# Moving the second-layer bias of the gated block from a TensorE matmul to a ScalarE write into PSUM, with the loads and scratch tensors that go with it

A Trainium2 kernel in raw Bass, reviewed for correctness before it was run.

## The reference

~~~python
import numpy as np
import jax
import jax.numpy as jnp
def _softmax(x, axis=-1):
    return jax.nn.softmax(x, axis=axis)
def _gelu(x):
    return jax.nn.gelu(x, approximate=True)
def _silu(x):
    return jax.nn.silu(x)
def _sigmoid(x):
    return jax.nn.sigmoid(x)
def _layernorm(x, axis=-1, eps=1e-05):
    m = jnp.mean(x, axis=axis, keepdims=True)
    v = jnp.var(x, axis=axis, keepdims=True)
    return (x - m) / jnp.sqrt(v + eps)
def _scatter_add(tgt, idx, src, axis=0):
    return tgt.at[idx].add(src)
def _segment_sum(src, seg, n):
    return jax.ops.segment_sum(src, seg, n)
kernel_name = 'mk_gnn_preln_d2_gnn_r64_890c57'
def setup_inputs(seed: int=0):
    np.random.seed(seed)
    _w = jnp.asarray
    def _rec_inputs():
        import jax
        import jax.numpy as jnp
        _gk = jax.random.key(seed)
        x = -0.0003713 + 1 * jax.random.normal(jax.random.fold_in(_gk, 1), (50000, 256), jnp.float32)
        src = jax.random.randint(jax.random.fold_in(_gk, 2), (25000,), 0, 50000, jnp.int32)
        dst = jax.random.randint(jax.random.fold_in(_gk, 3), (25000,), 0, 50000, jnp.int32)
        _o = jnp.argsort(dst, stable=True)
        src = src[_o]
        dst = dst[_o]
        edge_attr_17 = jax.random.uniform(jax.random.fold_in(_gk, 11), (25000, 17), jnp.float32, 0.0, 1)
        return (x, src, dst, edge_attr_17)
    x, src, dst, edge_attr_17 = _rec_inputs()
    def _L0_gnn_setup():
        import jax, jax.numpy as jnp
        import numpy as np
        N, E = (50000, 12500)
        D_IN = 256
        D_HID = 128
        D_RAW = 16
        LN_EPS = 1e-05
        def _glorot(key, shape):
            fan_in, fan_out = (shape[0], shape[1])
            lim = float(np.sqrt(6.0 / (fan_in + fan_out)))
            return jax.random.uniform(key, shape, jnp.float32, -lim, lim)
        key = jax.random.key(seed)
        ks = jax.random.split(key, 12)
        x = jax.random.normal(ks[0], (N, D_IN), jnp.float32)
        edge_index = jax.random.randint(ks[1], (2, E), 0, N, jnp.int64)
        edge_attr = jax.random.uniform(ks[2], (E, 1 + D_RAW), jnp.float32)
        return {'x': x, 'edge_index': edge_index, 'edge_attr': edge_attr, 'ew1': _glorot(ks[3], (D_RAW, D_HID)), 'eb1': jnp.zeros((D_HID,), jnp.float32), 'ew2': _glorot(ks[4], (D_HID, D_HID)), 'eb2': jnp.zeros((D_HID,), jnp.float32), 'lew': _glorot(ks[5], (D_HID, D_IN)), 'leb': jnp.zeros((D_IN,), jnp.float32), 'w1': _glorot(ks[6], (D_IN, D_IN)), 'b1': jnp.zeros((D_IN,), jnp.float32), 'ln_g': jnp.ones((D_IN,), jnp.float32), 'ln_b': jnp.zeros((D_IN,), jnp.float32), 'w2': _glorot(ks[7], (D_IN, D_IN)), 'b2': jnp.zeros((D_IN,), jnp.float32)}
    _L0_gnn_all = _L0_gnn_setup()
    _L0_gnn_in = {k: v for k, v in _L0_gnn_all.items() if k in ('ew1', 'eb1', 'ew2', 'eb2', 'lew', 'leb', 'w1', 'b1', 'ln_g', 'ln_b', 'w2', 'b2')}
    del _L0_gnn_all
    def _L1_gnn_setup():
        import jax, jax.numpy as jnp
        import numpy as np
        N = 50000
        E = 25000
        D = 256
        H = 256
        EPS = 1e-05
        def _gnn_layer(x, row, col, W, b, g, beta):
            n = x.shape[0]
            neigh = x[col]
            agg = jax.ops.segment_sum(neigh, row, num_segments=n)
            deg = jax.ops.segment_sum(jnp.ones((row.shape[0],), x.dtype), row, num_segments=n)
            deg = jnp.maximum(deg, 1.0)[:, None]
            h = (x + agg / deg) @ W.T + b
            mu = jnp.mean(h, axis=-1, keepdims=True)
            var = jnp.mean(jnp.square(h - mu), axis=-1, keepdims=True)
            hn = (h - mu) * jax.lax.rsqrt(var + EPS) * g + beta
            return jax.nn.silu(hn)
        key = jax.random.key(seed)
        ks = jax.random.split(key, 12)
        x = jax.random.normal(ks[0], (N, D), dtype=jnp.float32)
        edge_index = jax.random.randint(ks[1], (2, E), 0, N, dtype=jnp.int32)
        s0 = 1.0 / np.sqrt(D)
        s1 = 1.0 / np.sqrt(H)
        W0 = jax.random.uniform(ks[2], (H, D), jnp.float32, -s0, s0)
        b0 = jax.random.uniform(ks[3], (H,), jnp.float32, -s0, s0)
        g0 = jnp.ones((H,), jnp.float32)
        beta0 = jnp.zeros((H,), jnp.float32)
        W1 = jax.random.uniform(ks[4], (H, H), jnp.float32, -s1, s1)
        b1 = jax.random.uniform(ks[5], (H,), jnp.float32, -s1, s1)
        g1 = jnp.ones((H,), jnp.float32)
        beta1 = jnp.zeros((H,), jnp.float32)
        return {'x': x, 'edge_index': edge_index, 'W0': W0, 'b0': b0, 'g0': g0, 'beta0': beta0, 'W1': W1, 'b1': b1, 'g1': g1, 'beta1': beta1}
    _L1_gnn_all = _L1_gnn_setup()
    _L1_gnn_in = {k: v for k, v in _L1_gnn_all.items() if k in ('W0', 'b0', 'g0', 'beta0', 'W1', 'b1', 'g1', 'beta1')}
    del _L1_gnn_all
    return {'x': x, 'src': src, 'dst': dst, 'edge_attr_17': edge_attr_17, 'L0_gnn_ew1': _L0_gnn_in['ew1'], 'L0_gnn_eb1': _L0_gnn_in['eb1'], 'L0_gnn_ew2': _L0_gnn_in['ew2'], 'L0_gnn_eb2': _L0_gnn_in['eb2'], 'L0_gnn_lew': _L0_gnn_in['lew'], 'L0_gnn_leb': _L0_gnn_in['leb'], 'L0_gnn_w1': _L0_gnn_in['w1'], 'L0_gnn_b1': _L0_gnn_in['b1'], 'L0_gnn_ln_g': _L0_gnn_in['ln_g'], 'L0_gnn_ln_b': _L0_gnn_in['ln_b'], 'L0_gnn_w2': _L0_gnn_in['w2'], 'L0_gnn_b2': _L0_gnn_in['b2'], 'L1_gnn_W0': _L1_gnn_in['W0'], 'L1_gnn_b0': _L1_gnn_in['b0'], 'L1_gnn_g0': _L1_gnn_in['g0'], 'L1_gnn_beta0': _L1_gnn_in['beta0'], 'L1_gnn_W1': _L1_gnn_in['W1'], 'L1_gnn_b1': _L1_gnn_in['b1'], 'L1_gnn_g1': _L1_gnn_in['g1'], 'L1_gnn_beta1': _L1_gnn_in['beta1']}
def reference(x, src, dst, edge_attr_17, L0_gnn_ew1, L0_gnn_eb1, L0_gnn_ew2, L0_gnn_eb2, L0_gnn_lew, L0_gnn_leb, L0_gnn_w1, L0_gnn_b1, L0_gnn_ln_g, L0_gnn_ln_b, L0_gnn_w2, L0_gnn_b2, L1_gnn_W0, L1_gnn_b0, L1_gnn_g0, L1_gnn_beta0, L1_gnn_W1, L1_gnn_b1, L1_gnn_g1, L1_gnn_beta1):
    import jax
    import jax.numpy as jnp
    def _L0_gnn_ref(x, edge_index, edge_attr, ew1, eb1, ew2, eb2, lew, leb, w1, b1, ln_g, ln_b, w2, b2):
        import jax, jax.numpy as jnp
        import numpy as np
        N, E = (50000, 12500)
        D_IN = 256
        D_HID = 128
        D_RAW = 16
        LN_EPS = 1e-05
        def _glorot(key, shape):
            fan_in, fan_out = (shape[0], shape[1])
            lim = float(np.sqrt(6.0 / (fan_in + fan_out)))
            return jax.random.uniform(key, shape, jnp.float32, -lim, lim)
        src, dst = (edge_index[0], edge_index[1])
        polarity = jnp.clip(edge_attr[:, 0:1], 0.0, 1.0)
        raw = edge_attr[:, 1:]
        e = jax.nn.relu(raw @ ew1 + eb1) @ ew2 + eb2
        gated = e * (polarity + 0.01)
        edge_emb = gated @ lew + leb
        msg = jax.nn.relu(x[src] + edge_emb)
        aggr = jax.ops.segment_sum(msg, dst, num_segments=x.shape[0])
        h = x + aggr
        h1 = h @ w1 + b1
        mu = jnp.mean(h1, axis=-1, keepdims=True)
        var = jnp.mean(jnp.square(h1 - mu), axis=-1, keepdims=True)
        h1 = (h1 - mu) * jax.lax.rsqrt(var + LN_EPS) * ln_g + ln_b
        return jax.nn.relu(h1) @ w2 + b2
    def _L1_gnn_ref(x, edge_index, W0, b0, g0, beta0, W1, b1, g1, beta1):
        import jax, jax.numpy as jnp
        import numpy as np
        N = 50000
        E = 25000
        D = 256
        H = 256
        EPS = 1e-05
        def _gnn_layer(x, row, col, W, b, g, beta):
            n = x.shape[0]
            neigh = x[col]
            agg = jax.ops.segment_sum(neigh, row, num_segments=n)
            deg = jax.ops.segment_sum(jnp.ones((row.shape[0],), x.dtype), row, num_segments=n)
            deg = jnp.maximum(deg, 1.0)[:, None]
            h = (x + agg / deg) @ W.T + b
            mu = jnp.mean(h, axis=-1, keepdims=True)
            var = jnp.mean(jnp.square(h - mu), axis=-1, keepdims=True)
            hn = (h - mu) * jax.lax.rsqrt(var + EPS) * g + beta
            return jax.nn.silu(hn)
        row, col = (edge_index[0], edge_index[1])
        x = _gnn_layer(x, row, col, W0, b0, g0, beta0)
        x = _gnn_layer(x, row, col, W1, b1, g1, beta1)
        return x
    edge_index = jnp.stack([src, dst])
    h = jnp.maximum(_layernorm(x, axis=-1), 0.0)
    x = x + _L0_gnn_ref(h, edge_index, edge_attr_17, L0_gnn_ew1, L0_gnn_eb1, L0_gnn_ew2, L0_gnn_eb2, L0_gnn_lew, L0_gnn_leb, L0_gnn_w1, L0_gnn_b1, L0_gnn_ln_g, L0_gnn_ln_b, L0_gnn_w2, L0_gnn_b2)
    h = jnp.maximum(_layernorm(x, axis=-1), 0.0)
    x = x + _L1_gnn_ref(h, edge_index, L1_gnn_W0, L1_gnn_b0, L1_gnn_g0, L1_gnn_beta0, L1_gnn_W1, L1_gnn_b1, L1_gnn_g1, L1_gnn_beta1)
    return x
_drawn_inputs = setup_inputs
def setup_inputs(seed=0):
    import zlib
    import numpy as np
    out = dict(_drawn_inputs(seed))
    spreads = {'L0_gnn_eb1': (0.0, 0.757),
     'L0_gnn_eb2': (0.0, 0.606),
     'L0_gnn_leb': (0.0, 0.304),
     'L0_gnn_b1': (0.0, 0.1),
     'L0_gnn_ln_g': (1.0, 0.2),
     'L0_gnn_ln_b': (0.0, 0.1),
     'L0_gnn_b2': (0.0, 0.1),
     'L1_gnn_g0': (1.0, 0.2),
     'L1_gnn_beta0': (0.0, 0.1),
     'L1_gnn_g1': (1.0, 0.2),
     'L1_gnn_beta1': (0.0, 0.1)}
    factors = {'edge_attr_17': 3.644}
    for name, (base, spread) in spreads.items():
        noise = np.random.default_rng([zlib.crc32(name.encode()), seed]).standard_normal(out[name].shape)
        drawn = base * np.exp(spread * noise) if base else spread * noise
        out[name] = jnp.asarray(drawn.astype(out[name].dtype))
    for name, factor in factors.items():
        out[name] = (out[name] * factor).astype(out[name].dtype)
    return out
~~~

## The kernel before

This version passed the check below.

Parts that the change does not touch are left out, as marked.

~~~python
import concourse.bass as bass
from concourse import mybir
from contextlib import ExitStack
P = 128
D = 256
RAW = 16
EPS = 1e-5
NO_LANE = 512
SC = 10
NO_ROW = 1 << 20
NO_NODE = 1 << 23
F32 = mybir.dt.float32
BF16 = mybir.dt.bfloat16
I32 = mybir.dt.int32
ALU = mybir.AluOpType
ACT = mybir.ActivationFunctionType
def run_steps(eng, count, unroll, stages):
    stages = [(*stage, count)[:3] for stage in stages]
    deepest = max(lag for lag, _, _ in stages)
    first = deepest + unroll
    rounds = max(0, (count - 1 - first) // unroll)
    if rounds < 2:
# ... lines 23 to 35 left out
class Phase(ExitStack):
# ... lines 37 to 40 left out
    def sem(self, name):
        self.semaphores.append(self.nc.alloc_semaphore(name))
# ... lines 43 to 52 left out
def program(nc, x, src, dst, attr, ew1, eb1, ew2, eb2, lew, leb, w1, b1, ln_g, ln_b, w2, b2,
            wt0, bb0, g0, beta0, wt1, bb1, g1, beta1, out):
    N = x.shape[0]
    E = src.shape[0]
    EC = -(-E // P)
    LAST = E - (P - 1) * EC
    assert 0 < LAST <= EC and EC % 4 == 0
    PAIRS = -(-N // 256)
    assert PAIRS > 8
    assert EC == PAIRS
    TAIL = (N - (PAIRS - 1) * 256) // 2
    assert N % 2 == 0
    NT = 2 * PAIRS
    MR = P * EC
    rows = nc.dram_tensor("rows", (MR + 2 * N, D), F32, kind="Internal").ap()
    msg_rows, h2_rows, y_rows = rows[0:MR, :], rows[MR:MR + N, :], rows[MR + N:, :]
    x1_rows = nc.dram_tensor("x1_rows", (N, D), F32, kind="Internal").ap()
    slots = {side: nc.dram_tensor(f"slots_{side}", (P * NT, 2), I32, kind="Internal").ap()
             for side in ("dst", "src")}
    whole = ExitStack()
    with whole:
        def keep(name, shape, dt):
            return whole.enter_context(nc.sbuf_tensor(name, shape, dt))
        iota = keep("iota", [P, max(NT, P)], F32)
        ident = keep("ident", [P, P], F32)
        ones16 = keep("ones16", [P, P], BF16)
        eps = keep("eps", [P, 1], F32)
        w_sb = {n: keep(n + "_sb", [P, 2, D], F32) for n in ("w1", "w2", "wt0", "wt1")}
        bias3 = {n: keep(n + "_3", [P, D], BF16) for n in ("b1", "b2", "bb0", "bb1")}
        lng_sb = keep("lng_sb", [P, 2], F32)
        lnb_sb = keep("lnb_sb", [P, 2], F32)
        wide = {n: keep(n + "_wide", [P, (2 if n[0] == "g" else 1) * D], F32) for n in ("g0", "beta0", "g1", "beta1")}
        lane_of = {side: keep(f"lane_of_{side}", [P, NT], F32) for side in ("dst", "src")}
        row_of = {side: keep(f"row_of_{side}", [P, NT], I32) for side in ("dst", "src")}
        rdeg = keep("rdeg", [P, NT], F32)
        tile = {side: keep(f"tile_{side}", [P, EC], F32) for side in ("dst", "src")}
        before = keep("before", [P, P], BF16)
        rest = keep("rest", [P, P], BF16)
        banks = [whole.enter_context(nc.psum_tensor(f"bank{n}", [P, 512], F32)) for n in range(8)]
        counted = banks[7]
        crowd = dict(
            key={side: keep(f"key_{side}", [P, EC], F32) for side in ("dst", "src")},
            entry={side: keep(f"entry_{side}", [P, EC, 2], I32) for side in ("dst", "src")},
            count={side: keep(f"crowded_{side}", [P, 1], I32) for side in ("dst", "src")},
            tiles={side: nc.dram_tensor(f"crowded_tiles_{side}", (2 * P, 1), I32, kind="Internal").ap()
# ... lines 98 to 102 left out
        with edges:
            def ek(name, shape, dt):
                return edges.enter_context(nc.sbuf_tensor(name, shape, dt))
# ... lines 106 to 110 left out
                xrow=ek("xrow_of_src", [P, EC], I32),
                ew1=ek("ew1_sb", [RAW, P], F32), ew2=ek("ew2_sb", [P, P], F32),
                lew=ek("lew_sb", [P, D], F32), eb1=ek("eb1_sb", [P, 1], F32),
                eb2=ek("eb2_sb", [P, 1], F32), leb=ek("leb_wide", [P, D], F32))
            load_and_prepare(nc, setup, e, iota, ident, ones16, eps, w_sb, bias3, lng_sb, lnb_sb, wide,
                             slots, dict(w1=w1, w2=w2, wt0=wt0, wt1=wt1, b1=b1, b2=b2, bb0=bb0, bb1=bb1,
                                         ln_g=ln_g, ln_b=ln_b, g0=g0, beta0=beta0, g1=g1, beta1=beta1,
                                         src=src, dst=dst, attr=attr, ew1=ew1, ew2=ew2, lew=lew,
                                         eb1=eb1, eb2=eb2, leb=leb))
            messages(nc, setup, e, iota, ident, eps, slots["dst"], x, msg_rows, banks, counted)
        read_slots(nc, setup, e, "dst", counted, iota, crowd, slots["dst"], lane_of["dst"], row_of["dst"])
        crowded_tiles(nc, "A", "dst", EC, crowd, iota, lane_of, row_of, msg_rows, 0, banks)
        gated_block(nc, N, PAIRS, TAIL, iota, ident, ones16, eps, w_sb, bias3, lng_sb, lnb_sb,
                    lane_of["dst"], row_of["dst"], x, msg_rows, x1_rows, h2_rows, banks, e, slots["src"], counted)
        read_slots(nc, setup, e, "src", counted, iota, crowd, slots["src"], lane_of["src"], row_of["src"])
        crowded_tiles(nc, "B", "src", EC, crowd, iota, lane_of, row_of, rows[0:MR + N, :], 0, banks)
        mean_block(nc, "B", N, PAIRS, TAIL, iota, ident, ones16, eps, w_sb["wt0"], bias3["bb0"],
                   wide["g0"], wide["beta0"], lane_of["src"], row_of["src"], rdeg, h2_rows, rows[0:MR + N, :], None, y_rows, banks)
        name_rows_of_y(nc, MR, N, row_of["src"])
        crowded_tiles(nc, "C", "src", EC, crowd, iota, lane_of, row_of, rows, N, banks)
        mean_block(nc, "C", N, PAIRS, TAIL, iota, ident, ones16, eps, w_sb["wt1"], bias3["bb1"],
                   wide["g1"], wide["beta1"], lane_of["src"], row_of["src"], rdeg, y_rows, rows, x1_rows, out, banks)
def load_and_prepare(nc, dims, e, iota, ident, ones16, eps, w_sb, bias3, lng_sb, lnb_sb, wide, slots, a):
    N, EC, LAST, NT = dims["N"], dims["EC"], dims["LAST"], dims["NT"]
    own = Phase(nc)
    with own:
        def sb(name, shape, dt):
            return own.enter_context(nc.sbuf_tensor(name, shape, dt))
        def sem(name):
            return own.sem(name)
        empty = sb("empty", [P, NT, 2], I32)
        names = ("b1", "b2", "bb0", "bb1")
        raw = {n: sb(n + "_raw", [P, D], F32) for n in names}
        part = {n: sb(n + "_part", [P, D], BF16) for n in names}
        part2 = {n: sb(n + "_part2", [P, D], BF16) for n in names}
        left = {n: sb(n + "_left", [P, D], F32) for n in names}
        odd = {s: sb(f"odd_{s}", [P, EC], F32) for s in ("dst", "src")}
        bit = {s: sb(f"bit_{s}", [P, EC], I32) for s in ("dst", "src")}
        high = {s: sb(f"high_{s}", [P, EC], I32) for s in ("dst", "src")}
        weights_in = sem("weights_in")
        biases_in = sem("biases_in")
        ends_in = sem("ends_in")
        attr_in = sem("attr_in")
        padded = sem("padded")
# ... lines 155 to 160 left out
        averaged = sem("rows_averaged")
        taken_off = sem("means_taken_off")
        ended = sem("ended")
        numbered = sem("numbered")
        sets = [(w_sb[n][:, :, :], a[n].rearrange("(c p) n -> p c n", p=P)) for n in ("w1", "w2", "wt0", "wt1")]
        sets += [(e["ew1"][:, :], a["ew1"]), (e["ew2"][:, :], a["ew2"]), (e["lew"][:, :], a["lew"]),
                 (lng_sb[:, :], a["ln_g"].rearrange("(c p) -> p c", p=P)),
                 (lnb_sb[:, :], a["ln_b"].rearrange("(c p) -> p c", p=P)),
                 (e["eb1"][:, :], a["eb1"].rearrange("(p c) -> p c", c=1)),
                 (e["eb2"][:, :], a["eb2"].rearrange("(p c) -> p c", c=1)),
                 (e["leb"][:, :], a["leb"].partition_broadcast(P))]
        sets += [(wide[n][:, j * D:(j + 1) * D], a[n].partition_broadcast(P))
                 for n, j in (("g0", 0), ("g0", 1), ("beta0", 0), ("g1", 0), ("g1", 1), ("beta1", 0))]
        parts = [(0, 112), (112, P - 1)]
        centred = [(w_sb[n][:, f, :], f"{n}_{f}") for n in ("wt0", "wt1") for f in range(2)]
        centred_biases = [(raw[n][:, :], n) for n in ("bb0", "bb1")]
        sums = {n: sb("sums_" + n, [P, 6], F32) for _, n in centred + centred_biases}
        means = {n: sb("means_" + n, [P, 2], F32) for _, n in centred + centred_biases}
        with nc.Block() as block:
            @block.sync
            def _(sp):
                sp.wait_ge(padded, 3)
                for side in ("dst", "src"):
                    v = a[side]
                    for lo, hi in parts:
# ... lines 186 to 201 left out
            def _(act):
# ... lines 203 to 205 left out
                with nc.allow_non_contiguous_dma(reason="per-feature scales, 256 numbers each"):
                    for to, of in sets:
                        act.dma_start(to, of).then_inc(weights_in, 16)
                act.wait_ge(weights_in, 16 * len(sets))
            @block.gpsimd
            def _(pool):
# ... lines 212 to 217 left out
                pool.memset(empty[:, :, 1], NO_ROW).then_inc(empty_made, 1)
                pool.memset(ident[:, :], 1.0).then_inc(made, 1)
                pool.memset(e["before"][:, :], 1.0).then_inc(made, 1)
                pool.memset(e["rest"][:, :], 1.0).then_inc(made, 1)
                pool.memset(ones16[:, :], 1.0)
# ... lines 223 to 234 left out
            def _(dve):
                for n in names:
                    dve.memset(bias3[n][:, :], 0.0).then_inc(split, 1)
                dve.wait_ge(ends_in, 96)
                for side in ("dst", "src"):
# ... lines 240 to 280 left out
def read_slots(nc, dims, e, side, counted, iota, crowd, slots, lane_of, row_of):
    EC, NT = dims["EC"], dims["NT"]
    own = Phase(nc)
    with own:
        def sb(name, shape, dt):
            return own.enter_context(nc.sbuf_tensor(f"{name}_{side}", shape, dt))
# ... lines 287 to 295 left out
        with nc.Block() as block:
            @block.sync
            def _(sp):
# ... lines 299 to 301 left out
                sp.dma_start(crowd["tiles"][side].rearrange("(g p) w -> p (g w)", p=P), nth_i[:, :],
                             allow_slow_non_contiguous=True).then_inc(list_out, 16)
                sp.wait_ge(list_out, 16)
            @block.vector
            def _(dve):
                dve.tensor_scalar(over[:, :], counted[:, 0:NT], float(P), None, ALU.is_gt).then_inc(listed, 1)
                dve.wait_ge(listed, 1)
                dve.tensor_tensor_scan(running[:, :], over[:, :], over[:, :], 0.0, ALU.add,
# ... lines 310 to 322 left out
def messages(nc, dims, e, iota, ident, eps, slots, x, msg_rows, banks, counted):
    N, EC, NT = dims["N"], dims["EC"], dims["NT"]
    G = 4
    U = 6
    K = EC // G
    own = Phase(nc)
    with own:
        def sb(name, shape, dt):
            return own.enter_context(nc.sbuf_tensor(name, shape, dt))
        def sem(name):
            return own.sem(name)
        PADDED = G * 17 + P
# ... lines 335 to 389 left out
        with nc.Block() as block:
            @block.gpsimd
            def _(pool):
# ... lines 393 to 401 left out
                def scatter(i, c):
# ... lines 403 to 406 left out
                    for u in range(G):
                        pool.indirect_dma_start(
                            out=slots, out_offset=bass.IndirectOffsetOnAxis(ap=place_now[c % 2][:, u:u + 1], axis=0),
                            in_=entry_now[c % 2][:, 2 * u:2 * u + 2], in_offset=None,
                            bounds_check=P * NT - 1, oob_is_err=False).then_inc(scattered[c % 2], 16)
                def gather(i, c):
                    k = U * i + c
# ... lines 414 to 520 left out
            def _(dve):
                dve.memset(zero[:, :], 0.0).then_inc(zeroed, 1)
                def one_hot(i, c):
                    k = U * i + c
# ... lines 525 to 600 left out
def name_rows_of_y(nc, first, N, row_of):
    own = Phase(nc)
    with own:
        later = own.enter_context(nc.sbuf_tensor("later", list(row_of.shape), F32))
        compared = own.sem("compared")
        with nc.Block() as block:
            @block.vector
            def _(dve):
                dve.tensor_scalar(later[:, :], row_of[:, :], float(first), float(N), ALU.is_ge, ALU.mult).then_inc(compared, 1)
                dve.wait_ge(compared, 1)
                dve.tensor_tensor(row_of[:, :], row_of[:, :], later[:, :], ALU.add)
def crowded_tiles(nc, name, side, EC, crowd, iota, lane_of, row_of, table, shift, banks):
    own = Phase(nc)
    mean = name != "A"
    with own:
        def sb(n, shape, dt=F32):
            return own.enter_context(nc.sbuf_tensor(f"crowd{name}_{n}", shape, dt))
# ... lines 618 to 654 left out
        with nc.Block() as block:
# ... lines 656 to 667 left out
            def _(pool):
# ... lines 669 to 673 left out
                with pool.If(count > 0):
                    with pool.Fori(0, count) as j:
                        with pool.Fori(0, EC) as c:
# ... lines 677 to 681 left out
                            pool.indirect_dma_start(
                                out=rows[:, :], out_offset=None, in_=table,
                                in_offset=bass.IndirectOffsetOnAxis(ap=row_now[:, 0:1], axis=0),
                                bounds_check=table.shape[0] - 1, oob_is_err=False).then_inc(gathered, 16)
                            pool.wait_ge(product_done, n + 1)
                        if not mean:
                            t = pool.value_load(tiles[bass.ds(j, 1), :], min_val=0, max_val=last_tile)
                            pool.tensor_copy(target[:, :], row_of[side][:, bass.ds(t, 1)]).then_inc(target_copied, 1)
                            pool.wait_ge(target_copied, j + 1)
                            pool.wait_ge(result_ready, j + 1)
                            anchor_on_pool(pool, tick)
                            pool.indirect_dma_start(
                                out=table, out_offset=bass.IndirectOffsetOnAxis(ap=target[:, 0:1], axis=0),
                                in_=total[:, :], in_offset=None,
                                bounds_check=table.shape[0] - 1, oob_is_err=False).then_inc(result_out, 16)
                            pool.wait_ge(result_out, 16 * j + 16)
            @block.tensor
            def _(pe):
                count = pe.value_load(crowd["count"][side][0:1, 0:1], min_val=0, max_val=most)
                with pe.If(count > 0):
                    with pe.Fori(0, count) as j:
                        with pe.Fori(0, EC) as c:
# ... lines 704 to 706 left out
                            pe.matmul(deg_ps[:, 0:1], hot[:, :], ones[:, 0:1], start=True, stop=True)
                            pe.matmul(sum_ps[:, 0:D], hot[:, :], rows[:, :], start=True, stop=True).then_inc(product_done, 1)
                            pe.wait_ge(added, n + 1)
                            pe.wait_ge(counted, n + 1)
            @block.vector
            def _(dve):
# ... lines 713 to 715 left out
                with dve.If(count > 0):
                    with dve.Fori(0, count) as j:
# ... lines 718 to 725 left out
                        with dve.Fori(0, EC) as c:
# ... lines 727 to 729 left out
                            dve.wait_ge(column_ready, n + 1)
                            dve.tensor_scalar(hot[:, :], iota[:, 0:P], column[:, 0:1], None, ALU.is_equal).then_inc(hot_made, 1)
                            dve.wait_ge(product_done, n + 1)
                            dve.tensor_tensor(degree[:, 0:1], deg_ps[:, 0:1], degree[:, 0:1], ALU.add).then_inc(counted, 1)
                            dve.tensor_tensor(total[:, :], sum_ps[:, 0:D], total[:, :], ALU.add).then_inc(added, 1)
                            dve.wait_ge(added, n + 1)
                            dve.wait_ge(counted, n + 1)
                        if mean:
                            dve.tensor_scalar(degree[:, 1:2], degree[:, 0:1], 1.0, None, ALU.max).then_inc(ratio_ready, 1)
# ... lines 739 to 741 left out
                            dve.tensor_scalar(total[:, :], total[:, :], degree[:, 0:1], None, ALU.mult).then_inc(ratio_ready, 1)
                            dve.wait_ge(ratio_ready, 3 * j + 3)
                            dve.wait_ge(placed, j + 1)
                            dve.tensor_copy(row_of[side][:, bass.ds(t, 1)], place[:, :]).then_inc(target_copied, 1)
                            dve.wait_ge(target_copied, j + 1)
                            dve.tensor_scalar(place[:, :], place[:, :], float(P), None, ALU.add).then_inc(placed, 1)
                        dve.tensor_copy(lane_of[side][:, bass.ds(t, 1)], crowd["lane"][:, 0:1]).then_inc(result_ready, 1)
                        dve.wait_ge(result_out, 16 * j + 16)
def pair_rows(table, k):
    return table[bass.ds(256 * k, 256), :].rearrange("(p j) d -> p (j d)", j=2)
def last_rows(table, k, lanes):
    return table[256 * k:256 * k + 2 * lanes, :].rearrange("(p j) d -> p (j d)", j=2)
def gated_block(nc, N, K, TAIL, iota, ident, ones16, eps, w_sb, bias3, lng_sb, lnb_sb, lane_of, row_of,
                x, msg_rows, x1_rows, h2_rows, banks, e, slots, counted):
    U = 8
    NT = 2 * K
    own = Phase(nc)
    with own:
        def sb(name, shape, dt=F32):
            return own.enter_context(nc.sbuf_tensor(name, shape, dt))
        def ring(name, n, shape, dt=F32):
            return [sb(f"{name}{m}", shape, dt) for m in range(n)]
        def sem(name):
            return own.sem("A_" + name)
        xb = ring("xb", 8, [P, 512])
# ... lines 767 to 775 left out
        tick = sb("tick", [P, 2])
        GX, GH, GY = 0, 1, 2
        st = ring("st", 2, [P, 6, 6])
        mv = ring("mv", 2, [P, 6, 2])
        sd = ring("sd", 2, [P, 6])
        rs = ring("rs", 2, [P, 6])
        nm = ring("nm", 2, [P, 6])
        LX, LH, LY = 0, 3, 6
        STEPS = K + LY
        ht_ps, h1_ps, o_ps, zt_ps = banks[0:2], banks[2:4], banks[4:6], banks[6]
        hot_src = ring("hot_src", 4, [P, NT], BF16)
        picked = ring("picked_src", 2, [P, NT], BF16)
        zero = sb("zero_src", [P, NT], BF16)
        rank = sb("rank_src", [P, K])
        tile, entry = e["tile"]["src"], e["entry"]["src"]
        place_now = ring("place_nowA", 4, [P, 1], I32)
        entry_now = ring("entry_nowA", 4, [P, 2], I32)
        x_in = [sem(f"x_in{m}") for m in range(8)]
        msg_in = [sem(f"msg_in{m}") for m in range(8)]
        stored = [sem(f"stored{m}") for m in range(4)]
        scattered = [sem(f"scattered{m}") for m in range(4)]
        cleared = sem("cleared")
        rows_copied = sem("rows_copied")
        entry_copied = sem("entry_copied")
        hot_made = sem("hot_made")
        st_done = {g: sem(f"st_done{g}") for g in (GX, GH, GY)}
        mv_set = sem("mv_set")
        mv_done = sem("mv_done")
        sd_done = sem("sd_done")
        rs_done = sem("rs_done")
        nm_done = sem("nm_done")
        h_ready = sem("h_ready")
        ht_done = sem("ht_done")
        ht_ready = sem("ht_ready")
        h1_done = sem("h1_done")
        z_ready = sem("z_ready")
        zt_done = sem("zt_done")
        r_ready = sem("r_ready")
        o_done = sem("o_done")
        x1_ready = sem("x1_ready")
        h2_ready = sem("h2_ready")
        zeroed = sem("zeroed_src")
        hot_src_made = sem("hot_src_made")
        added = sem("added_src")
        ranked = sem("ranked_src")
        totalled = sem("totalled_src")
        placed = sem("placed")
        with nc.Block() as block:
            @block.sync
            def _(sp):
                def load(i, c):
                    k = U * i + c
                    wait(sp, x1_ready, k - 7)
                    full = not (isinstance(k, int) and k == K - 1)
                    lanes = P if full else TAIL
                    sp.dma_start(xb[c % 8][0:lanes, :], pair_rows(x, k) if full else last_rows(x, k, lanes)).then_inc(x_in[c % 8], 16)
                def store(i, c):
                    k = U * i + c
# ... lines 834 to 843 left out
            def _(pool):
                pool.memset(tick[:, :], 0.0).then_inc(cleared, 1)
                pool.wait_ge(cleared, 1)
                def copy_rows(i, c):
                    k = U * i + c
                    wait(pool, msg_in[c % 8], 32 * (i + c // 8))
                    pool.tensor_copy(rows_now[c % 8][:, :], row_of[:, bass.ds(2 * k, 2)]).then_inc(rows_copied, 1)
                def copy_entry(i, c):
                    n = U * i + c
                    wait(pool, scattered[c % 4], 16 * (2 * i + c // 4))
                    pool.tensor_copy(entry_now[c % 4][:, :],
                                     entry[:, bass.ds(n, 1), :].rearrange("p c w -> p (c w)")).then_inc(entry_copied, 1)
                def ready(i, c):
                    pool.wait_ge(placed, U * i + c + 1)
                    pool.wait_ge(entry_copied, U * i + c + 1)
                def gather(i, c):
# ... lines 860 to 866 left out
                    for j in range(2):
                        pool.indirect_dma_start(
                            out=mb[c % 8][:, j, :], out_offset=None, in_=msg_rows,
                            in_offset=bass.IndirectOffsetOnAxis(ap=rows_now[c % 8][:, j:j + 1], axis=0),
                            bounds_check=msg_rows.shape[0] - 1, oob_is_err=False).then_inc(msg_in[c % 8], 16)
                def scatter(i, c):
                    pool.indirect_dma_start(
                        out=slots, out_offset=bass.IndirectOffsetOnAxis(ap=place_now[c % 4][:, 0:1], axis=0),
                        in_=entry_now[c % 4][:, :], in_offset=None,
                        bounds_check=P * NT - 1, oob_is_err=False).then_inc(scattered[c % 4], 16)
                run_steps(pool, K, U, [(0, copy_rows), (5, copy_entry), (5, ready), (0, gather), (5, scatter)])
                for m in range(4):
                    pool.wait_ge(scattered[m], 16 * ((K - m + 3) // 4))
            @block.tensor
            def _(pe):
                def turn_and_sum(i, c):
                    k = U * i + c
                    pe.wait_ge(h_ready, k + 1)
                    pe.wait_ge(hot_made, k + 1)
                    pe.wait_ge(msg_in[c % 8], 32 * (i + c // 8 + 1))
                    wait(pe, ht_ready, k - 1)
                    for f in range(2):
                        for j in range(2):
                            to = ht_ps[c % 2][:, (2 * f + j) * P:(2 * f + j + 1) * P]
                            pe.matmul(to, h[c % 2][:, j * D + f * P:j * D + (f + 1) * P], ident[:, :],
                                      is_transpose=True, start=True, stop=False)
                            last = pe.matmul(to, mb[c % 8][:, j, f * P:(f + 1) * P], hot[c % 2][:, j, :],
                                             start=False, stop=True)
                    last.then_inc(ht_done, 1)
                def layer(i, c, ready, read, operand, w, bias, to, done):
                    k = U * i + c
                    pe.wait_ge(ready, k + 1)
                    wait(pe, read, k - 1)
                    for j in range(2):
                        part = to[c % 2][:, j * D:(j + 1) * D]
                        pe.matmul(part, ones16[:, :], bias[:, :], start=True, stop=False)
                        for f in range(2):
                            last = pe.matmul(part, operand[c % 2][:, f, j, :], w[:, f, :], start=False, stop=(f == 1))
                    last.then_inc(done, 1)
                def first(i, c):
                    layer(i, c, ht_ready, z_ready, ht, w_sb["w1"], bias3["b1"], h1_ps, h1_done)
                def turn(i, c):
                    k = U * i + c
                    pe.wait_ge(z_ready, k + 1)
                    wait(pe, r_ready, k)
                    for f in range(2):
                        for j in range(2):
                            last = pe.matmul(zt_ps[:, (2 * f + j) * P:(2 * f + j + 1) * P],
                                             z[c % 2][:, j * D + f * P:j * D + (f + 1) * P], ident[:, :],
                                             is_transpose=True, start=True, stop=True)
                    last.then_inc(zt_done, 1)
                def second(i, c):
                    layer(i, c, r_ready, x1_ready, r, w_sb["w2"], bias3["b2"], o_ps, o_done)
                def count_earlier_lanes(i, c):
                    n = U * i + c
                    pe.wait_ge(hot_src_made, n + 1)
                    pe.matmul(counted[:, 0:NT], e["before"][:, :], hot_src[c % 4][:, :], start=False,
                              stop=True, skip_group_check=True).then_inc(added, 1)
                def count_the_rest(i, c):
                    n = U * i + c
                    pe.wait_ge(ranked, n + 1)
                    pe.matmul(counted[:, 0:NT], e["rest"][:, :], hot_src[c % 4][:, :], start=False,
                              stop=True, skip_group_check=True).then_inc(totalled, 1)
                pe.wait_ge(zeroed, 1)
                pe.matmul(counted[:, 0:NT], e["before"][:, :], zero[:, :], start=True, stop=True)
                run_steps(pe, K, U, [(2, count_the_rest), (1, count_earlier_lanes), (2, turn_and_sum), (5, second), (4, turn), (2, first)])
            @block.scalar
            def _(act):
                def root(i, c):
                    s = U * i + c
                    wait(act, rs_done, s - 1)
                    act.wait_ge(mv_done, s + 1)
                    act.activation(sd[c % 2][:, :], mv[c % 2][:, :, 1], ACT.Sqrt, bias=eps[:, 0:1]).then_inc(sd_done, 1)
                def normalise(i, c, group, lag, func, to, of, done):
                    s = c + lag
                    act.wait_ge(nm_done, U * i + s + 1)
                    for j in range(2):
                        m = 2 * group + j
                        last = act.activation(to[:, j * D:(j + 1) * D], of[:, j * D:(j + 1) * D], func,
                                              bias=nm[s % 2][:, m:m + 1], scale=rs[s % 2][:, m:m + 1])
                    last.then_inc(done, 1)
                def h_out(i, c):
                    wait(act, ht_done, U * i + c - 1)
                    normalise(i, c, GX, LX, ACT.Relu, h[c % 2], xb[c % 8], h_ready)
                def ht_out(i, c):
                    k = U * i + c
                    wait(act, h1_done, k - 1)
                    act.wait_ge(ht_done, k + 1)
                    act.activation(ht[c % 2][:, :, :, :].rearrange("p f j n -> p (f j n)"), ht_ps[c % 2][:, :],
                                   ACT.Copy).then_inc(ht_ready, 1)
                def z_out(i, c):
                    wait(act, zt_done, U * i + c - 1)
                    normalise(i, c, GH, LH, ACT.Identity, z[c % 2], h1_ps[c % 2], z_ready)
                def r_out(i, c):
                    k = U * i + c
                    wait(act, o_done, k - 1)
                    act.wait_ge(zt_done, k + 1)
                    for f in range(2):
                        last = act.activation(r[c % 2][:, f, :, :].rearrange("p j n -> p (j n)"),
                                              zt_ps[:, f * D:(f + 1) * D], ACT.Relu,
                                              bias=lnb_sb[:, f:f + 1], scale=lng_sb[:, f:f + 1])
                    last.then_inc(r_ready, 1)
                def h2_out(i, c):
                    wait(act, stored[c % 4], 32 * (2 * i + c // 4))
                    normalise(i, c, GY, LY, ACT.Relu, h2[c % 4], x1[c % 4], h2_ready)
                run_steps(act, K, U, [(4, z_out), (1, h_out), (2, ht_out), (7, h2_out), (4, r_out), (0, root, STEPS)])
            @block.vector
            def _(dve):
                dve.memset(zero[:, :], 0.0).then_inc(zeroed, 1)
                for m in range(2):
                    dve.memset(mv[m][:, :, :], 1.0).then_inc(mv_set, 1)
                dve.wait_ge(mv_set, 2)
                def take_stats(i, c, group, lag, of):
                    for j in range(2):
                        last = dve.bn_stats(st[(c + lag) % 2][:, 2 * group + j, :], of[:, j * D:(j + 1) * D])
                    last.then_inc(st_done[group], 1)
                def stats_x(i, c):
                    dve.wait_ge(x_in[c % 8], 16 * (i + c // 8 + 1))
                    take_stats(i, c, GX, LX, xb[c % 8])
                def stats_h(i, c):
                    wait(dve, mv_done, U * i + c + LH - 1)
                    dve.wait_ge(h1_done, U * i + c + 1)
                    take_stats(i, c, GH, LH, h1_ps[c % 2])
                def stats_y(i, c):
                    dve.wait_ge(x1_ready, U * i + c + 1)
                    take_stats(i, c, GY, LY, x1[c % 4])
                def one_hot(i, c):
# ... lines 994 to 1018 left out
                def factors(i, c):
                    s = U * i + c
                    if isinstance(s, int):
                        for done, lag in ((h_ready, LX), (z_ready, LH), (h2_ready, LY)):
                            wait(dve, done, min(s - 1 - lag, K))
                    else:
                        dve.wait_ge(h2_ready, s - 1 - LY)
                        dve.wait_ge(h_ready, s - 1 - LX)
                        dve.wait_ge(z_ready, s - 1 - LH)
                    dve.wait_ge(sd_done, s + 1)
                    dve.reciprocal(rs[c % 2][:, :], sd[c % 2][:, :]).then_inc(rs_done, 1)
# ... lines 1030 to 1032 left out
                def residual(i, c):
                    k = U * i + c
                    wait(dve, stored[c % 4], 32 * (2 * i + c // 4))
                    wait(dve, h2_ready, k - 3)
                    dve.wait_ge(o_done, k + 1)
                    dve.tensor_tensor(x1[c % 4][:, :], o_ps[c % 2][:, :], xb[c % 8][:, :], ALU.add).then_inc(x1_ready, 1)
                def hot_chunk(i, c):
                    n = U * i + c
# ... lines 1041 to 1059 left out
def mean_block(nc, name, N, K, TAIL, iota, ident, ones16, eps, w, bias, g_wide, b_wide, lane_of, row_of, rdeg,
               own_rows, table, residual_rows, result, banks):
    U = 6
    last_layer = residual_rows is not None
    own = Phase(nc)
    with own:
        def sb(n, shape, dt=F32):
            return own.enter_context(nc.sbuf_tensor(f"{name}_{n}", shape, dt))
# ... lines 1068 to 1113 left out
        with nc.Block() as block:
            @block.sync
            def _(sp):
                def load(i, c):
# ... lines 1118 to 1120 left out
                    lanes = P if full else TAIL
                    sp.dma_start(hb[c % 6][0:lanes, :], pair_rows(own_rows, k) if full else last_rows(own_rows, k, lanes)).then_inc(h_in[c % 6], 16)
                def load_residual(i, c):
                    k = U * i + c
# ... lines 1125 to 1127 left out
                    sp.dma_start(xb[c % 6][0:lanes, :],
                                 pair_rows(residual_rows, k) if full else last_rows(residual_rows, k, lanes)).then_inc(x_in[c % 6], 16)
                def store(i, c):
                    k = U * i + c
                    full = not (isinstance(k, int) and k == K - 1)
                    lanes = P if full else TAIL
                    sp.wait_ge(res_ready if last_layer else y_ready, k + 1)
                    b = res if last_layer else y
                    sp.dma_start(pair_rows(result, k) if full else last_rows(result, k, lanes),
# ... lines 1137 to 1144 left out
            def _(pool):
                pool.memset(tick[:, :], 0.0).then_inc(cleared, 1)
                pool.wait_ge(cleared, 1)
                def copy_rows(i, c):
                    k = U * i + c
                    wait(pool, nb_in[c % 6], 32 * (i + c // 6))
                    pool.tensor_copy(rows_now[c % 6][:, :], row_of[:, bass.ds(2 * k, 2)]).then_inc(rows_copied, 1)
                def gather(i, c):
                    k = U * i + c
# ... lines 1154 to 1159 left out
                    for j in range(2):
                        pool.indirect_dma_start(
                            out=nb[c % 6][:, j, :], out_offset=None, in_=table,
                            in_offset=bass.IndirectOffsetOnAxis(ap=rows_now[c % 6][:, j:j + 1], axis=0),
                            bounds_check=table.shape[0] - 1, oob_is_err=False).then_inc(nb_in[c % 6], 16)
                run_steps(pool, K, U, [(0, copy_rows), (0, gather)])
            @block.tensor
            def _(pe):
# ... lines 1168 to 1181 left out
                def turn(i, c):
                    k = U * i + c
                    pe.wait_ge(hm_ready, k + 1)
                    wait(pe, ht_ready, k - 1)
                    for f in range(2):
                        for j in range(2):
# ... lines 1188 to 1190 left out
                    last.then_inc(ht_done, 1)
                def layer(i, c):
                    k = U * i + c
                    pe.wait_ge(ht_ready, k + 1)
                    wait(pe, ss_done, k - 1)
                    for j in range(2):
# ... lines 1197 to 1203 left out
            def _(act):
                def root(i, c):
                    k = U * i + c
                    if c % 3 != 2 and not (isinstance(k, int) and k == K - 1):
# ... lines 1208 to 1306 left out
_INS = ['x', 'src', 'dst', 'edge_attr_17', 'L0_gnn_ew1', 'L0_gnn_eb1', 'L0_gnn_ew2', 'L0_gnn_eb2', 'L0_gnn_lew',
        'L0_gnn_leb', 'L0_gnn_w1', 'L0_gnn_b1', 'L0_gnn_ln_g', 'L0_gnn_ln_b', 'L0_gnn_w2', 'L0_gnn_b2',
        'L1_gnn_W0', 'L1_gnn_b0', 'L1_gnn_g0', 'L1_gnn_beta0', 'L1_gnn_W1', 'L1_gnn_b1', 'L1_gnn_g1', 'L1_gnn_beta1']
def kernel(**inputs):
# ... lines 1311 to 1316 left out
    for name in _INS:
# ... lines 1318 to 1322 left out
        args.append(nc.dram_tensor(f"in_{name}_dram", a.shape, _mybir.dt.from_np(a.dtype), kind="ExternalInput").ap())
    shape = _np.asarray(inputs['x']).shape
    args.append(nc.dram_tensor("out_0_dram", shape, _mybir.dt.from_np(_np.dtype('float32')), kind="ExternalOutput").ap())
# ... lines 1326 to 1329 left out
~~~

## The change

The second linear layer of the gated block used to open each accumulation group with a matmul of ones against a three-part bf16 split of `b2`. The new version keeps `b2` as a wide fp32 tile. ScalarE copies that tile into the output bank one step ahead, and the four weight matmuls then accumulate onto it. Two zero matmuls at the start set the written-bits of both output banks, so no later matmul there needs `start=True`. This takes two matmuls per step off TensorE and drops `b2` from the bf16 splitting.

~~~diff
--- before.py
+++ after.py
@@ -77,12 +77,13 @@
         ident = keep("ident", [P, P], F32)
         ones16 = keep("ones16", [P, P], BF16)
         eps = keep("eps", [P, 1], F32)
         w_sb = {n: keep(n + "_sb", [P, 2, D], F32) for n in ("w1", "w2", "wt0", "wt1")}
-        bias3 = {n: keep(n + "_3", [P, D], BF16) for n in ("b1", "b2", "bb0", "bb1")}
+        bias3 = {n: keep(n + "_3", [P, D], BF16) for n in ("b1", "bb0", "bb1")}
         lng_sb = keep("lng_sb", [P, 2], F32)
         lnb_sb = keep("lnb_sb", [P, 2], F32)
-        wide = {n: keep(n + "_wide", [P, (2 if n[0] == "g" else 1) * D], F32) for n in ("g0", "beta0", "g1", "beta1")}
+        wide = {n: keep(n + "_wide", [P, (1 if n[0:4] == "beta" else 2) * D], F32)
+                for n in ("g0", "beta0", "g1", "beta1", "b2")}
         lane_of = {side: keep(f"lane_of_{side}", [P, NT], F32) for side in ("dst", "src")}
         row_of = {side: keep(f"row_of_{side}", [P, NT], I32) for side in ("dst", "src")}
         rdeg = keep("rdeg", [P, NT], F32)
         tile = {side: keep(f"tile_{side}", [P, EC], F32) for side in ("dst", "src")}
@@ -119,9 +120,9 @@
                                          eb1=eb1, eb2=eb2, leb=leb))
             messages(nc, setup, e, iota, ident, eps, slots["dst"], x, msg_rows, banks, counted)
         read_slots(nc, setup, e, "dst", counted, iota, crowd, slots["dst"], lane_of["dst"], row_of["dst"])
         crowded_tiles(nc, "A", "dst", EC, crowd, iota, lane_of, row_of, msg_rows, 0, banks)
-        gated_block(nc, N, PAIRS, TAIL, iota, ident, ones16, eps, w_sb, bias3, lng_sb, lnb_sb,
+        gated_block(nc, N, PAIRS, TAIL, iota, ident, ones16, eps, w_sb, bias3, wide["b2"], lng_sb, lnb_sb,
                     lane_of["dst"], row_of["dst"], x, msg_rows, x1_rows, h2_rows, banks, e, slots["src"], counted)
         read_slots(nc, setup, e, "src", counted, iota, crowd, slots["src"], lane_of["src"], row_of["src"])
         crowded_tiles(nc, "B", "src", EC, crowd, iota, lane_of, row_of, rows[0:MR + N, :], 0, banks)
         mean_block(nc, "B", N, PAIRS, TAIL, iota, ident, ones16, eps, w_sb["wt0"], bias3["bb0"],
@@ -138,9 +139,9 @@
             return own.enter_context(nc.sbuf_tensor(name, shape, dt))
         def sem(name):
             return own.sem(name)
         empty = sb("empty", [P, NT, 2], I32)
-        names = ("b1", "b2", "bb0", "bb1")
+        names = ("b1", "bb0", "bb1")
         raw = {n: sb(n + "_raw", [P, D], F32) for n in names}
         part = {n: sb(n + "_part", [P, D], BF16) for n in names}
         part2 = {n: sb(n + "_part2", [P, D], BF16) for n in names}
         left = {n: sb(n + "_left", [P, D], F32) for n in names}
@@ -169,9 +170,10 @@
                  (e["eb1"][:, :], a["eb1"].rearrange("(p c) -> p c", c=1)),
                  (e["eb2"][:, :], a["eb2"].rearrange("(p c) -> p c", c=1)),
                  (e["leb"][:, :], a["leb"].partition_broadcast(P))]
         sets += [(wide[n][:, j * D:(j + 1) * D], a[n].partition_broadcast(P))
-                 for n, j in (("g0", 0), ("g0", 1), ("beta0", 0), ("g1", 0), ("g1", 1), ("beta1", 0))]
+                 for n, j in (("g0", 0), ("g0", 1), ("beta0", 0), ("g1", 0), ("g1", 1), ("beta1", 0),
+                              ("b2", 0), ("b2", 1))]
         parts = [(0, 112), (112, P - 1)]
         centred = [(w_sb[n][:, f, :], f"{n}_{f}") for n in ("wt0", "wt1") for f in range(2)]
         centred_biases = [(raw[n][:, :], n) for n in ("bb0", "bb1")]
         sums = {n: sb("sums_" + n, [P, 6], F32) for _, n in centred + centred_biases}
@@ -750,9 +752,9 @@
 def pair_rows(table, k):
     return table[bass.ds(256 * k, 256), :].rearrange("(p j) d -> p (j d)", j=2)
 def last_rows(table, k, lanes):
     return table[256 * k:256 * k + 2 * lanes, :].rearrange("(p j) d -> p (j d)", j=2)
-def gated_block(nc, N, K, TAIL, iota, ident, ones16, eps, w_sb, bias3, lng_sb, lnb_sb, lane_of, row_of,
+def gated_block(nc, N, K, TAIL, iota, ident, ones16, eps, w_sb, bias3, b2_wide, lng_sb, lnb_sb, lane_of, row_of,
                 x, msg_rows, x1_rows, h2_rows, banks, e, slots, counted):
     U = 8
     NT = 2 * K
     own = Phase(nc)
@@ -784,9 +786,9 @@
         STEPS = K + LY
         ht_ps, h1_ps, o_ps, zt_ps = banks[0:2], banks[2:4], banks[4:6], banks[6]
         hot_src = ring("hot_src", 4, [P, NT], BF16)
         picked = ring("picked_src", 2, [P, NT], BF16)
-        zero = sb("zero_src", [P, NT], BF16)
+        zero = sb("zero_src", [P, 512], BF16)
         rank = sb("rank_src", [P, K])
         tile, entry = e["tile"]["src"], e["entry"]["src"]
         place_now = ring("place_nowA", 4, [P, 1], I32)
         entry_now = ring("entry_nowA", 4, [P, 2], I32)
@@ -806,8 +808,10 @@
         nm_done = sem("nm_done")
         h_ready = sem("h_ready")
         ht_done = sem("ht_done")
         ht_ready = sem("ht_ready")
+        opened = sem("opened")
+        o_biased = sem("o_biased")
         h1_done = sem("h1_done")
         z_ready = sem("z_ready")
         zt_done = sem("zt_done")
         r_ready = sem("r_ready")
@@ -892,20 +896,18 @@
                                       is_transpose=True, start=True, stop=False)
                             last = pe.matmul(to, mb[c % 8][:, j, f * P:(f + 1) * P], hot[c % 2][:, j, :],
                                              start=False, stop=True)
                     last.then_inc(ht_done, 1)
-                def layer(i, c, ready, read, operand, w, bias, to, done):
-                    k = U * i + c
-                    pe.wait_ge(ready, k + 1)
-                    wait(pe, read, k - 1)
+                def first(i, c):
+                    k = U * i + c
+                    pe.wait_ge(ht_ready, k + 1)
+                    wait(pe, z_ready, k - 1)
                     for j in range(2):
-                        part = to[c % 2][:, j * D:(j + 1) * D]
-                        pe.matmul(part, ones16[:, :], bias[:, :], start=True, stop=False)
+                        part = h1_ps[c % 2][:, j * D:(j + 1) * D]
+                        pe.matmul(part, ones16[:, :], bias3["b1"][:, :], start=True, stop=False)
                         for f in range(2):
-                            last = pe.matmul(part, operand[c % 2][:, f, j, :], w[:, f, :], start=False, stop=(f == 1))
-                    last.then_inc(done, 1)
-                def first(i, c):
-                    layer(i, c, ht_ready, z_ready, ht, w_sb["w1"], bias3["b1"], h1_ps, h1_done)
+                            last = pe.matmul(part, ht[c % 2][:, f, j, :], w_sb["w1"][:, f, :], start=False, stop=(f == 1))
+                    last.then_inc(h1_done, 1)
                 def turn(i, c):
                     k = U * i + c
                     pe.wait_ge(z_ready, k + 1)
                     wait(pe, r_ready, k)
@@ -915,9 +917,16 @@
                                              z[c % 2][:, j * D + f * P:j * D + (f + 1) * P], ident[:, :],
                                              is_transpose=True, start=True, stop=True)
                     last.then_inc(zt_done, 1)
                 def second(i, c):
-                    layer(i, c, r_ready, x1_ready, r, w_sb["w2"], bias3["b2"], o_ps, o_done)
+                    k = U * i + c
+                    pe.wait_ge(r_ready, k + 1)
+                    pe.wait_ge(o_biased, k + 1)
+                    for j in range(2):
+                        for f in range(2):
+                            last = pe.matmul(o_ps[c % 2][:, j * D:(j + 1) * D], r[c % 2][:, f, j, :], w_sb["w2"][:, f, :],
+                                             start=False, stop=True, skip_group_check=True)
+                    last.then_inc(o_done, 1)
                 def count_earlier_lanes(i, c):
                     n = U * i + c
                     pe.wait_ge(hot_src_made, n + 1)
                     pe.matmul(counted[:, 0:NT], e["before"][:, :], hot_src[c % 4][:, :], start=False,
@@ -927,9 +936,12 @@
                     pe.wait_ge(ranked, n + 1)
                     pe.matmul(counted[:, 0:NT], e["rest"][:, :], hot_src[c % 4][:, :], start=False,
                               stop=True, skip_group_check=True).then_inc(totalled, 1)
                 pe.wait_ge(zeroed, 1)
-                pe.matmul(counted[:, 0:NT], e["before"][:, :], zero[:, :], start=True, stop=True)
+                pe.matmul(counted[:, 0:NT], e["before"][:, :], zero[:, 0:NT], start=True, stop=True)
+                for b in o_ps:
+                    last = pe.matmul(b[:, :], ones16[:, :], zero[:, :], start=True, stop=True)
+                last.then_inc(opened, 1)
                 run_steps(pe, K, U, [(2, count_the_rest), (1, count_earlier_lanes), (2, turn_and_sum), (5, second), (4, turn), (2, first)])
             @block.scalar
             def _(act):
                 def root(i, c):
@@ -968,9 +980,13 @@
                     last.then_inc(r_ready, 1)
                 def h2_out(i, c):
                     wait(act, stored[c % 4], 32 * (2 * i + c // 4))
                     normalise(i, c, GY, LY, ACT.Relu, h2[c % 4], x1[c % 4], h2_ready)
-                run_steps(act, K, U, [(4, z_out), (1, h_out), (2, ht_out), (7, h2_out), (4, r_out), (0, root, STEPS)])
+                def put_b2(i, c):
+                    wait(act, x1_ready, U * i + c - 1)
+                    act.activation(o_ps[c % 2][:, :], b2_wide[:, :], ACT.Copy).then_inc(o_biased, 1)
+                act.wait_ge(opened, 1)
+                run_steps(act, K, U, [(4, z_out), (1, h_out), (2, ht_out), (7, h2_out), (4, put_b2), (4, r_out), (0, root, STEPS)])
             @block.vector
             def _(dve):
                 dve.memset(zero[:, :], 0.0).then_inc(zeroed, 1)
                 for m in range(2):
~~~

## The check

The check is the build for the chip, then a run in the instruction-level simulator with its race detector on. The run must end, and the outputs must be finite and agree with the reference within bounds. The ways it can end:

A. it passes
B. a data race: two accesses to the same memory (SBUF, PSUM or DRAM) that nothing orders, a PSUM bank conflict among them
C. a semaphore race: a wait that different increments can meet, or an increment or clear that is not ordered with a wait and can change what the wait sees
D. deadlock or hang: instructions wait on each other for ever, whether the build finds the cycle, the simulator stops, or the run times out
E. NaN or inf turns up in an output or on the way
F. wrong values: finite, but they differ from the reference by more than the check allows
G. a read of memory that was never written or still holds another tile's data, or an access out of bounds
H. the build refuses the kernel: no space, an operand or instruction that the hardware rules do not allow, or a check of the builder such as low-precision accumulation
I. the chip stops the program with an error

## The review, before the run

**Written-bits of banks 4 and 5 (highest risk).** The Trainium skill's PSUM page says ScalarE writes neither set nor clear these bits, and that a non-start matmul adds only where the bit is set. A nonzero seed is therefore safe only if every bit stays set.
- The opening matmul `pe.matmul(b[:, :], ones16[:, :], zero[:, :], start=True, stop=True)` covers all 128 partitions and all 512 columns of each bank in `o_ps`.
- In this block the other `start=True` matmuls go to `ht_ps` (0–1), `h1_ps` (2–3), `zt_ps` (6) and `counted` (7). None clears banks 4 or 5 again.
- `second` uses `start=False, stop=True, skip_group_check=True`, the form already proven on `counted`. The sum is `b2` plus two products per half.

**Order on `o_ps[c % 2]`.** For trip k the sequence is as follows.
- `put_b2(k)` waits `x1_ready >= k-1`, so residual k-2, the last reader of that bank, has finished.
- That residual itself waited for `o_done`, so the matmuls of k-2 are finished too.
- `second(k)` waits `o_biased >= k+1`, and `residual(k)` waits `o_done >= k+1`.
- For k = 0 and 1 the wait is on -1 and 0, and `act.wait_ge(opened, 1)` covers both. The increment sits on the second opening matmul, and TensorE completes in program order.
- The direct `x1_ready` wait dropped from TensorE is kept transitively through ScalarE. Trip k-1 uses the other bank, so there is no collision.

**Counts.** `o_biased` gets one increment per trip, 196 in all, and the last wait is 196. `opened` gets one increment. `x1_ready` still has only VectorE as its producer.

**Deadlock.** At ScalarE step s, `put_b2(s-4)` needs residual s-6.
- That needs `second(s-6)` at TensorE step s-1, which needs `r_out(s-6)` and `put_b2(s-6)` from ScalarE step s-2.
- `ht_out(s-2)`, earlier in ScalarE step s, already needs `turn_and_sum(s-2)` from TensorE step s, so TensorE step s-1 is over by then.
- `root(s)` in the same ScalarE step already needs `stats_y(s-6)`, hence residual s-6. The new wait only moves that need ahead of `r_out(s-4)`, which first feeds TensorE step s+1. No cycle appears.
- The waits before the loops run VectorE memset, TensorE, ScalarE, with nothing coming back.

**Reuse of `r`.** `r_out(k)` still waits `o_done >= k-1`, so `r[c % 2]` is free.

**Shapes and loads.** `wide["b2"]` is [128, 512], and both halves are loaded by `("b2", 0), ("b2", 1)`. The width rule still gives 512 for `g0` and `g1` and 256 for `beta0` and `beta1`. The visible ScalarE wait is `16 * len(sets)`, so it grows with the list. `zero` is now 512 wide and is fully memset. The `counted` opening slices it to `0:NT` = 392. The call and the signature both place `b2_wide` after `bias3`. No visible line still names `bias3["b2"]` or the removed `layer` of this block.

**Engine rules.** ScalarE writes fp32 into PSUM from SBUF, which is allowed, and 512 fp32 values fill exactly one bank. `Copy` is already used in this loop by `ht_out`.

**Space.** Growth while this block runs is about 2048 - 512 + 240 bytes, under 2 KiB per partition. The visible rings of this block and the kept tiles come to roughly 57 KiB against about 208 KiB usable. There are two more semaphores.

**Numerics.** `b2` is now exact fp32 in the bank, at least as accurate as the three bf16 parts. Accumulation stays fp32.

**Least trusted place.** The left-out part of `load_and_prepare` deserves the least trust. `names` shrank from four to three, so `split` and probably `biases_in` now get fewer increments. `dve.wait_ge(ends_in, 96)` shows that literal counts occur in this function. A literal 64 on `biases_in` would wait for ever, since three loads give 48. The loops over `names` and the `len(sets)` wait make derived counts more likely. A left-out use of `zero[:, :]` at width 392 is a smaller doubt.

Chances: A 83%, B 3%, C 2%, D 5%, E 1%, F 3%, G 1%, H 2%, I 0%.

Forecast: A

## The result

The version passed the check.

## Which parts matter

Each of these was run through the same check:

- the change without its part at lines 931 to 972 (from `pe.matmul(counted[:, 0:NT], e["before"][:, :], zero[:, :], start=True,`) of the kernel before: was refused by the build ("AssertionError: matmul output free dimension mismatch: expected 512 (rhs free dimension), but got 392 /   line 1335, in kernel: program(nc, *args) /   line 124, in program: gated_block(nc, N, PAIRS, TAIL, iota, ident, ones16, eps, w_sb, bias3, wide["b2"], lng_sb, lnb_sb,")

## Why

The version passed, so its ordering and its values held over the whole simulated run. The one run with a part left out settles a narrower point, taken up at the end.

**The seed in banks 4 and 5.** `put_b2` writes a nonzero seed from ScalarE, and `second` adds to it with `start=False`. The Trainium skill's PSUM page says that ScalarE writes leave the written-bits alone. It also says that a matmul without the start flag adds only where the bit is set.
- The bits come from `pe.matmul(b[:, :], ones16[:, :], zero[:, :], start=True, stop=True)`, run once per bank over 128 partitions and 512 columns.
- Every other `start=True` matmul shown in `gated_block` goes to banks 0–3, 6 or 7, so these bits stay set.
- Two slips would have broken this (neither was run). With `zero` left at 392 columns and the opening cut to match, columns 392 to 511 would have had clear bits. In the first trip on each bank, the first matmul to reach those 120 columns (`j` = 1, `f` = 0) would then have overwritten the seed there. With `start=True` in `second`, the bias would have been lost, because that flag clears the bits of the whole bank.

**Reuse of the output bank.** The removed `layer` made TensorE wait on `x1_ready` before it wrote `o_ps[c % 2]`. The new `second` has no such wait and relies on `put_b2`.
- For trip k, `wait(act, x1_ready, U * i + c - 1)` asks for k-1 increments, so residual k-2, the last reader of that bank, is done.
- `pe.wait_ge(o_biased, k + 1)` then places the matmuls after the seed. `dve.wait_ge(o_done, k + 1)` places the residual after the matmuls.
- While ScalarE seeds one bank, trip k-1 uses the other, so no two engines meet in one bank.
- Without the wait in `put_b2`, nothing direct would have kept the seed of trip k off the bank that residual k-2 was reading (not run).

**The first two trips.** `act.wait_ge(opened, 1)` follows the second opening matmul, so both banks are open before any seed. A second route exists: in the stage lags, `(2, ht_out)` comes before `(4, put_b2)`. `ht_out(0)` waits for `ht_done`, whose matmul follows the opening in TensorE's program order. The run does not show whether `opened` is needed as well.

**Deadlock.** In ScalarE step s, `put_b2(s-4)` waits for residual s-6.
- That residual needs `second(s-6)`, which belongs to TensorE step s-1.
- `second(s-6)` needs `put_b2(s-6)` and `r_out(s-6)`, both in ScalarE step s-2.
- The TensorE and ScalarE steps named here are earlier than step s. The order of VectorE's stages is in left-out lines. The run ended, so no cycle closed there either.

**Counts.** K is 196. `o_biased` rises once per trip and is last awaited at 196. `opened` rises once and is awaited at 1. Dropping `b2` from `names` takes at least one increment off `split`, whose waits are in left-out lines of `load_and_prepare`. The run ended, so no wait there was left short.

**What the partial run decides.** With the part at lines 931 to 972 left out, the opening kept `zero[:, :]` at 512 columns against `counted[:, 0:NT]` at 392. The build refused it with "expected 512 (rhs free dimension), but got 392". So the slice `zero[:, 0:NT]` is needed once `zero` is widened. That part also holds the two opening matmuls and `put_b2`, but the refusal came before any of them ran. The need for the opening, for `opened` and for the wait inside `put_b2` therefore rests on the code and the skill page.

## On a chip

The PSUM page of the Trainium skill reports that on trn2 a matmul without the start flag adds onto ScalarE-written data where the bit is set, so the seed should hold on a chip. The same page still advises that a seed written by ScalarE or VectorE be 0 on trn2, because 0 is safe whether the bits are set or clear. Nothing shown settles whether the accumulate flags of these matmuls reach the chip exactly as written, which the seed depends on.

## The review in hindsight

The forecast was right. The step that decided it was the pairing of "A nonzero seed is therefore safe only if every bit stays set" with the list of banks that the other `start=True` matmuls reach. The second was "The direct `x1_ready` wait dropped from TensorE is kept transitively through ScalarE", worked out with the k-2 residual.

The review also named the line that the partial run later turned on: "The `counted` opening slices it to `0:NT` = 392."

One small gap is the line that `act.wait_ge(opened, 1)` covers trips 0 and 1. It does, but `ht_out(0)`, earlier on ScalarE, already waits for a TensorE matmul issued after the opening. The review names no other guard, though by the stage lags the semaphore is not the only one.

The doubt kept for literal counts in `load_and_prepare` was fair, since those lines are left out, and the run closed it.

## What to carry to other kernels

When a PSUM accumulation is seeded by ScalarE or VectorE with a nonzero value, check that an earlier matmul set the written-bits over every column and quadrant that the seed uses. Check too that no later start-flag matmul, and no PE transpose of 1- or 2-byte elements, reaches the same bank and quadrants, since both clear the bits. When a wait is taken off one engine because another engine now writes the buffer first, trace the chain from the last reader through the new writer with trip numbers. When a shared scratch tensor is widened, look at every use that took it whole: in the partial run the build refused a matmul whose operand had kept the full width.
